# A change to a kernel

A Trainium2 kernel in raw Bass for eight cores. Each change is traced through the code before it is run; then its result is given, and at the end why.

## The inputs

The reference program's inputs, by name, type and shape, before any split over the cores:

~~~text
x: float32 [32, 64, 256]
ctx_2048: float32 [32, 64, 256]
L0_xattn_gamma: float32 [64]
L0_xattn_beta: float32 [64]
L0_xattn_Wq: float32 [512, 64]
L0_xattn_bq: float32 [512]
L0_xattn_Wkv: float32 [1024, 64]
L0_xattn_bkv: float32 [1024]
L0_xattn_Wo: float32 [64, 512]
L0_xattn_bo: float32 [64]
L1_xattn_ln1_w: float32 [256]
L1_xattn_ln1_b: float32 [256]
L1_xattn_ln2_w: float32 [256]
L1_xattn_ln2_b: float32 [256]
L1_xattn_maa_x: float32 [256]
L1_xattn_maa_w: float32 [256]
L1_xattn_maa_k: float32 [256]
L1_xattn_maa_v: float32 [256]
L1_xattn_maa_r: float32 [256]
L1_xattn_maa_g: float32 [256]
L1_xattn_maa_w1: float32 [256, 160]
L1_xattn_maa_w2: float32 [5, 32, 256]
L1_xattn_time_decay: float32 [256]
L1_xattn_decay_w1: float32 [256, 64]
L1_xattn_decay_w2: float32 [64, 256]
L1_xattn_faaaa: float32 [32, 8, 1]
L1_xattn_Wr: float32 [256, 256]
L1_xattn_Wk: float32 [256, 256]
L1_xattn_Wv: float32 [256, 256]
L1_xattn_Wg: float32 [256, 256]
L1_xattn_Wo: float32 [256, 256]
L1_xattn_gn_w: float32 [256]
L1_xattn_gn_b: float32 [256]
L1_xattn_fmaa_k: float32 [256]
L1_xattn_fmaa_r: float32 [256]
L1_xattn_fWk: float32 [256, 256]
L1_xattn_fWr: float32 [256, 256]
L1_xattn_fWv: float32 [256, 256]
~~~

## The kernel

This version passes the check below. Parts that the changes do not touch are left out, as marked.

~~~python
import numpy as np
import concourse.bass as bass
from concourse import mybir
from concourse.alu_op_type import AluOpType as ALU
from contextlib import ExitStack
from typing import Callable, NamedTuple
FP32 = mybir.dt.float32
FR = mybir.dt.float32r
BF16 = mybir.dt.bfloat16
ACT = mybir.ActivationFunctionType
CORES = 8
B_ALL, L, C = 32, 64, 256
B = B_ALL // CORES
P = 128
PAIRS = B // 2
CC = 64
HP = 4
H = 2 * HP
QT = C // P
UNITS = B * HP
T = B * L
TT = T // P
CT = C // P
HS = 8
MAA = 5
MD = 32
DD = 64
EPS = 1e-5
VECTORS = ["ln1_w", "ln1_b", "ln2_w", "ln2_b", "maa_x", "maa_w", "maa_k", "maa_v", "maa_r", "maa_g",
           "time_decay", "faaaa", "gn_w", "gn_b", "fmaa_k", "fmaa_r"]
SQUARES = ["Wr", "Wk", "Wv", "Wg", "Wo", "fWk", "fWr", "fWv"]
FIELDS0 = [("block", P), ("gamma", 1), ("beta", 1), ("wq", HP * CC), ("wk", HP * CC), ("bq", 2 * HP),
           ("wv", HP * CC), ("wo", HP * CC), ("bv", HP), ("bo", 1), ("ident", P)]
FIELDS = [*[(n, CT) for n in VECTORS],
# ... lines 35 to 37 left out
def offsets(fields):
    at, out = 0, {}
    for name, width in fields:
        out[name] = (at, width)
        at += width
    return out, at
OFF, WIDTH = offsets(FIELDS)
OFF0, WIDTH0 = offsets(FIELDS0)
PARTS0 = [0, OFF0["wq"][0], OFF0["wv"][0], WIDTH0]
def build(nc, dram):
    with ExitStack() as es:
        def sb(name, shape, dtype=FP32):
            return es.enter_context(nc.sbuf_tensor(name, shape, dtype))
        def sem(name):
            return es.enter_context(nc.semaphore(name))
        shared = Shared(nc, es, sb, sem)
# ... lines 54 to 57 left out
            def _(sp):
                for layer in (first, second):
                    layer.sync(sp)
            @program.gpsimd
            def _(pool):
                for layer in (first, second):
                    layer.gpsimd(pool)
            @program.vector
            def _(dve):
                for layer in (first, second):
                    layer.vector(dve)
            @program.scalar
            def _(act):
                for layer in (first, second):
                    layer.scalar(act)
            @program.tensor
            def _(pe):
                for layer in (first, second):
                    layer.tensor(pe)
# ... lines 77 to 82 left out
class Shared:
    def __init__(self, nc, es, sb, sem):
        self.psum = es.enter_context(nc.psum_tensor("psum", [P, 8 * 512], FP32))
        self.banks = [self.psum[:, b * 512:(b + 1) * 512] for b in range(8)]
# ... lines 87 to 103 left out
    def par(self, name, *dims):
        at, width = OFF[name]
        v = self.params[:, at:at + width]
        return v.rearrange("p (a b) -> p a b", a=dims[0]) if dims else v
    def keep_clock(self, nc, bank, n):
        for _ in range(n):
            nc.tensor.matmul(bank[:, :], self.idle[:, 0:P], self.idle[:, :], start=True, stop=True)
class Norm:
# ... lines 112 to 123 left out
        self.turned = sem("turned_" + name)
# ... lines 125 to 127 left out
    def moments(self, nc, dve, X, j):
        nc.vector.bn_stats(self.stat[:, j, :], X[:, j, :]).then_inc(self.stats_done, 1)
        dve.wait_ge(self.stats_done, j + 1)
        nc.vector.bn_aggr(self.mom[:, j, :], self.stat[:, j, :]).then_inc(self.moments_done, 1)
    def inverse_std(self, nc, act, eps, j):
        act.wait_ge(self.moments_done, j + 1)
        nc.scalar.activation(self.rstd[:, j:j + 1], self.mom[:, j, 1:2], ACT.Ln, bias=eps[:, 0:1])\
            .then_inc(self.log_done, 1)
        act.wait_ge(self.log_done, j + 1)
        nc.scalar.activation(self.rstd[:, j:j + 1], self.rstd[:, j:j + 1], ACT.Exp, scale=-0.5)\
            .then_inc(self.rstd_done, 1)
    def normalise(self, nc, dve, X, j):
        dve.wait_ge(self.rstd_done, j + 1)
        nc.vector.tensor_scalar(self.xh[:, j, :], X[:, j, :], self.mom[:, j, 0:1], self.rstd[:, j:j + 1],
                                ALU.subtract, ALU.mult).then_inc(self.normalised, 1)
    def turn(self, nc, pe, banks, ident, tokens):
        for j in tokens:
            pe.wait_ge(self.normalised, j + 1)
            for c in range(CT):
                ins = nc.tensor.transpose(banks[c][:, j * P:(j + 1) * P], self.xh[:, j, c * P:(c + 1) * P],
                                          ident[:, :])
                if j == tokens[-1]:
                    ins.then_inc(self.turned, 1)
    def tokens_before(self, c, tokens):
        return by_sample(self.sx[:, c, :])[:, tokens, :], self.xa[:, c, tokens, 0:L], self.xa[:, c, tokens, 1:L + 1]
    def affine(self, nc, act, banks, weight, bias, samples, done=0):
        for c in range(CT):
            act.wait_ge(self.turned, done + c + 1)
            nc.scalar.activation(self.xa[:, c, samples, 1:L + 1], by_sample(banks[c][:, 0:T])[:, samples, :],
                                 ACT.Identity, scale=weight[:, c:c + 1], bias=bias[:, c:c + 1])\
                .then_inc(self.affine_done, 1)
    def diff(self, nc, dve, c, samples, done=0):
        dve.wait_ge(self.affine_done, done + (c + 1 if done else CT))
        dve.wait_ge(self.state_in, 1)
        difference, before, token = self.tokens_before(c, samples)
        nc.vector.tensor_tensor(difference, before, token, ALU.subtract).then_inc(self.diff_done, 1)
def by_sample(t):
    return t.rearrange("p (b l) -> p b l", l=L)
PAIR_SAMPLES = [slice(0, 2), slice(2, 4)]
def low_inputs(nc, dve, shared, pair):
    N1 = shared.norm1
    samples, done = PAIR_SAMPLES[pair], CT * pair
    for c in range(CT):
        N1.diff(nc, dve, c, samples, done)
    for c in range(CT):
        dve.wait_ge(N1.diff_done, done + c + 1)
        difference, _, token = N1.tokens_before(c, samples)
        nc.vector.scalar_tensor_tensor(by_sample(shared.xx[:, c, :])[:, samples, :], difference,
                                       shared.par("maa_x")[:, c:c + 1], token, ALU.mult, ALU.add)\
            .then_inc(shared.low_input, 1)
def low_products(nc, pe, shared, pair, low_banks):
    maa_w1 = shared.par("maa_w1", CT)
    for bank, cols in zip(low_banks, (slice(0, P), slice(P, P + MD))):
        for ci in range(CT):
            pe.wait_ge(shared.low_input, CT * pair + ci + 1)
            ins = nc.tensor.matmul(bank, maa_w1[:, ci, cols], shared.xx[:, ci, pair * P:(pair + 1) * P],
                                   start=ci == 0, stop=ci == CT - 1)
        ins.then_inc(shared.low_product, 1)
def attention(nc, sb, sem, shared, dram):
    banks, X, ident, norm1 = shared.banks, shared.X, shared.ident, shared.norm1
    p0 = sb("params0_sb", [P, WIDTH0])
    def par0(name, *dims):
        at, width = OFF0[name]
        t = p0[:, at:at + width]
        return t.rearrange("p (a b) -> p a b", a=dims[0]) if dims else t
    wq, wk, wv, wo = (par0(n, HP, CC) for n in ("wq", "wk", "wv", "wo"))
    bq, bv, block = par0("bq", HP, 2), par0("bv"), par0("block")
    SCALE = CC ** -0.5
    HALF = [slice(0, CC), slice(CC, P)]
    HALF_PAIRS = [(h, copy) for h in range(2) for copy in range(2)]
    stats = sb("stats", [P, PAIRS, 6])
    moments = sb("moments", [P, PAIRS, 2])
    offset = sb("offset", [P, PAIRS])
    spread = sb("spread_sq", [P, PAIRS])
    rstd = sb("gn_rstd_sb", [P, PAIRS])
    gn_scale = sb("gn_scale", [P, PAIRS])
    shift_neg = sb("shift_neg", [P, PAIRS])
    gn_shift = sb("gn_shift", [P, PAIRS])
    out_bias = sb("out_bias", [P, 1])
    wqk = sb("wqk", [P, HP, 2, CC])
    qq_bias = sb("qq_bias", [P, HP])
    wz = sb("wz", [P, HP, 2, CC])
# ... lines 210 to 213 left out
    PROBS = 2
    probs = sb("probs", [P, PROBS, 2, QT, C])
    neg_max = sb("neg_max", [P, 2, 4])
    sums = sb("sums", [P, 2, 4])
    recip = sb("recip", [P, 2, 4])
    pT = sb("pT", [P, 2, 2, QT, C])
    turned = banks[4:6]
    acc = [banks[6 + s][:, 0:C] for s in range(2)]
    spare = banks[7]
    block_mean, block_var = spare[:, 0:PAIRS], spare[:, PAIRS:2 * PAIRS]
    qk_fold = [b[:, 0:HP * CC].rearrange("p (v c) -> p v c", v=HP) for b in banks[0:2]]
    bias_fold = banks[6][:, 0:2 * HP].rearrange("p (v h) -> p v h", h=2)
    z_fold = [b[:, 0:HP * CC].rearrange("p (v c) -> p v c", v=HP) for b in (spare, banks[6])]
    bias_out = banks[6][:, C:C + 1]
    def scores(g, h):
        return banks[2 * (g % 2) + h]
    def both_scores(g):
        first = shared.psum[:, 4 * (g % 2) * C:4 * (g % 2 + 1) * C]
        return first.rearrange("p (a n) -> p a n", n=C)
    def by_head(bank):
        return bank[:, :].rearrange("p (h c) -> p h c", h=H)
    def blocks(bank):
        return bank[:, :].rearrange("p (b q) -> p b q", q=CC)
    def row_half(g, r):
        return pT[:, g % 2, :, :, :].rearrange("p h k (a r q) -> p (h k a) r q", a=QT, r=2)[:, :, r, :]
    loaded_x = sem("loaded_x")
    loaded0 = [sem(f"loaded0_part{part}") for part in range(3)]
    loaded_cd = [sem("loaded_cd0"), sem("loaded_cd1")]
    loaded_params = sem("loaded_params")
# ... lines 243 to 257 left out
    wqk_by_act = sem("wqk_by_act")
    wqk_by_dve = sem("wqk_by_dve")
    qq_bias_ready = sem("qq_bias_ready")
    wz_by_act = sem("wz_by_act")
    wz_by_dve = sem("wz_by_dve")
    out_bias_ready = sem("out_bias_ready")
    xn_ready = sem("xn_ready")
    scores_ready = sem("scores_ready")
    max_ready = sem("max_ready")
    probs_ready = sem("probs_ready")
    recip_ready = sem("recip_ready")
    norm_ready = sem("norm_ready")
    turned_ready = sem("turned_ready")
    pT_by_act = sem("pT_by_act")
    pT_by_dve = sem("pT_by_dve")
    qq_full = sem("qq_full")
    qq_by_act = sem("qq_by_act")
    qq_by_dve = sem("qq_by_dve")
    z_full = sem("z_full")
    z_by_act = sem("z_by_act")
    z_by_dve = sem("z_by_dve")
    attended = sem("attended")
    first_added = sem("first_added")
    residual_added = sem("residual_added")
    IN_SLOT = {1: ("z", 1), 3: ("qq", 4), 5: ("qq", 5), 6: ("qq", 6), 7: ("qq", 7), 8: ("z", 2), 10: ("z", 3),
               13: ("ln", 0)}
    def product_banks(kind, n):
        if kind == "qq" and n in (1, 3):
            return (banks[2], banks[3]) if n == 1 else (spare, banks[6])
        return turned
    def sync(sp):
        sp.dma_start(X[:, :, :], dram["x_dram"].rearrange("(a s) l n -> (s l) a n", s=2)).then_inc(loaded_x, 16)
        for half in range(2):
            sp.dma_start(cd[HALF[half], :, :], dram["ctx_dram"].rearrange("b l n -> l b n"))\
                .then_inc(loaded_cd[half], 16)
        last = slice(*PARTS0[2:4])
        sp.dma_start(p0[:, last], dram["params0_dram"][:, last]).then_inc(loaded0[2], 16)
        for loaded in (loaded0[1], *loaded_cd, loaded0[2]):
            sp.wait_ge(loaded, 16)
        sp.dma_start(shared.shift[:, :, :, :], dram["shift_dram"]).then_inc(loaded_shift, 16)
        sp.dma_start(shared.state[:, :, :, :], dram["state_dram"]).then_inc(loaded_state, 16)
        sp.dma_start(shared.params[:, :], dram["params_dram"]).then_inc(loaded_params, 16)
    def gpsimd(pool):
        pool.wait_ge(loaded0[2], 16)
        nc.gpsimd.tensor_copy(ident[:, :], par0("ident")).then_inc(ident_copied, 1)
        def normalise(g, h):
            s = g % 2
            pool.wait_ge(recip_ready, 2 * g + h + 1)
            for q in range(QT):
                n = 2 * h + q
                row = probs[:, g % PROBS, h, q, :]
                nc.gpsimd.tensor_scalar(row, row, recip[:, s, n:n + 1], 1.0, ALU.mult, ALU.mult)\
                    .then_inc(norm_ready, 1)
        for g in range(UNITS):
            for h in range(2):
                normalise(g, h)
            if g == UNITS // 2 + 1:
                pool.wait_ge(loaded_shift, 16)
                nc.gpsimd.tensor_copy(norm1.xa[:, :, :, 0], shared.shift[:, 1, :, :]).then_inc(norm1.state_in, 1)
                nc.gpsimd.tensor_copy(shared.norm2.xa[:, :, :, 0], shared.shift[:, 0, :, :])\
                    .then_inc(shared.norm2.state_in, 1)
                pool.wait_ge(loaded_state, 16)
                nc.gpsimd.tensor_copy(shared.a[:, :, :, 0], shared.state.rearrange("p c t b -> p (c t) b"))\
                    .then_inc(shared.constants_ready, 1)
                nc.gpsimd.memset(shared.wd[:, :, :, 0:1], 0.0).then_inc(shared.constants_ready, 1)
                pool.wait_ge(loaded_params, 16)
                at = OFF["gn_w"][0]
                nc.gpsimd.tensor_scalar(shared.gn_half.rearrange("p a c -> p (a c)"),
# ... lines 326 to 333 left out
    def vector(dve):
# ... lines 335 to 346 left out
        dve.wait_ge(gn_offsets, 1)
        nc.vector.tensor_tensor(spread[:, :], offset[:, :], offset[:, :], ALU.mult).then_inc(gn_offsets, 1)
        dve.wait_ge(gn_offsets, 2)
        nc.vector.tensor_tensor(spread[:, :], spread[:, :], var, ALU.add).then_inc(gn_offsets, 1)
        dve.wait_ge(qk_folded, 1)
        nc.vector.tensor_scalar(wqk[:, :, 1, :], qk_fold[1], SCALE, None, ALU.mult).then_inc(wqk_by_dve, 1)
        dve.wait_ge(gn_rstd, 1)
        nc.vector.tensor_scalar(gn_scale[:, :], rstd[:, :], par0("gamma"), None, ALU.mult).then_inc(gn_affine, 1)
        dve.wait_ge(gn_affine, 1)
        nc.vector.tensor_tensor(shift_neg[:, :], gn_scale[:, :], block_mean, ALU.mult).then_inc(gn_affine, 1)
        dve.wait_ge(gn_affine, 2)
        nc.vector.tensor_scalar(gn_shift[:, :], shift_neg[:, :], -1.0, par0("beta"), ALU.mult, ALU.add)\
            .then_inc(gn_affine, 1)
        dve.wait_ge(gn_affine, 3)
        for p in range(PAIRS):
            nc.vector.tensor_scalar(xn[:, p, :], X[:, p, :], gn_scale[:, p:p + 1], gn_shift[:, p:p + 1],
                                    ALU.mult, ALU.add).then_inc(xn_ready, 1)
        dve.wait_ge(bias_folded, 1)
        for h in range(2):
# ... lines 366 to 368 left out
        def row_max(g):
            dve.wait_ge(scores_ready, g + 1)
            nc.vector.tensor_reduce(neg_max[:, g % 2, :], both_scores(g), mybir.AxisListType.X, ALU.max, negate=True)\
                .then_inc(max_ready, 1)
        def invert_sums(g, h):
            s, cols = g % 2, slice(2 * h, 2 * h + 2)
            dve.wait_ge(probs_ready, 4 * g + 2 * h + 2)
            nc.vector.reciprocal(recip[:, s, cols], sums[:, s, cols]).then_inc(recip_ready, 1)
        def take(kind, n):
            bank = product_banks(kind, n)
            if kind == "qq":
                p, v = divmod(n, HP)
                dve.wait_ge(qq_full, n + 1)
                nc.vector.tensor_scalar(qq[:, 2 * p + 1, v, :], bank[1][:, 0:C], qq_bias[:, v:v + 1], None, ALU.add)\
                    .then_inc(qq_by_dve, 1)
            elif kind == "ln":
                dve.wait_ge(norm1.turned, CT)
                nc.vector.tensor_scalar(norm1.xa[:, 1, PAIR_SAMPLES[0], 1:L + 1], by_sample(bank[1][:, 0:P]),
                                        shared.par("ln1_w")[:, 1:2], shared.par("ln1_b")[:, 1:2], ALU.mult, ALU.add)\
                    .then_inc(norm1.affine_done, 1)
            else:
                dve.wait_ge(z_full, n + 1)
                nc.vector.tensor_copy(z[:, n, 1, :, :], by_head(bank[1])).then_inc(z_by_dve, 1)
        def take_pT(g):
            dve.wait_ge(turned_ready, g + 1)
            if g > 1:
                dve.wait_ge(attended, g - 1)
            nc.vector.tensor_copy(row_half(g, 1), blocks(turned[1])).then_inc(pT_by_dve, 1)
        def add_residual(m, part):
            i, s = divmod(m, 2)
            rows = HALF[s]
            if part == 0:
                dve.wait_ge(attended, HP * (m + 1))
                nc.vector.scalar_tensor_tensor(X[rows, i, :], acc[s][0:CC], out_bias[rows, 0:1], X[rows, i, :],
                                               ALU.add, ALU.add).then_inc(first_added, 1)
            else:
                dve.wait_ge(first_added, m + 1)
                nc.vector.tensor_tensor(X[rows, i, :], acc[s][CC:P], X[rows, i, :], ALU.add)\
                    .then_inc(residual_added, 1)
        take("qq", 0)
# ... lines 409 to 411 left out
        dve.wait_ge(z_folded, 1)
        nc.vector.tensor_copy(wz[:, :, 1, :], z_fold[1]).then_inc(wz_by_dve, 1)
        nc.vector.tensor_tensor(out_bias[:, :], par0("bo"), bias_out, ALU.add).then_inc(out_bias_ready, 1)
        invert_sums(0, 0)
        row_max(1)
        invert_sums(0, 1)
        dve.wait_ge(out_bias_ready, 1)
        take("z", 0)
        invert_sums(1, 0)
        take("qq", 3)
        for g in range(UNITS):
            m, v = divmod(g, HP)
            if g > 0:
                take_pT(g - 1)
            if g in IN_SLOT:
                take(*IN_SLOT[g])
            if g + 2 < UNITS:
                row_max(g + 2)
            if g + 1 < UNITS:
                for h in range(2) if g > 0 else (1,):
                    invert_sums(g + 1, h)
            if m > 0 and v in (1, 2):
                add_residual(m - 1, v - 1)
            if m == B - 2 and v == 3:
                dve.wait_ge(residual_added, 2)
                norm1.moments(nc, dve, X, 0)
            if m == B - 1 and v == 0:
                norm1.normalise(nc, dve, X, 0)
        take_pT(UNITS - 1)
        low_inputs(nc, dve, shared, 0)
        for part in range(2):
            add_residual(B - 1, part)
        dve.wait_ge(residual_added, B)
        norm1.moments(nc, dve, X, 1)
        norm1.normalise(nc, dve, X, 1)
    def scalar(act):
        for part in range(2):
            cols = slice(*PARTS0[part:part + 2])
            act.dma_start(p0[:, cols], dram["params0_dram"][:, cols]).then_inc(loaded0[part], 16)
        act.preload_act_table_set("natural_log_exp_and_others")
        act.wait_ge(eps_set, 1)
        act.wait_ge(gn_vars, 1)
        nc.scalar.activation(rstd[:, :], block_var, ACT.Ln, bias=shared.eps[:, 0:1]).then_inc(gn_log, 1)
        act.wait_ge(gn_log, 1)
# ... lines 456 to 459 left out
        def exps(g, h):
            s = g % 2
            act.wait_ge(max_ready, g + 1)
            if g >= PROBS:
                act.wait_ge(turned_ready, g - PROBS + 1)
            for q in range(QT):
                n = 2 * h + q
                nc.scalar.activation(probs[:, g % PROBS, h, q, :], scores(g, h)[:, q * C:(q + 1) * C], ACT.Exp,
                                     bias=neg_max[:, s, n:n + 1], accum_out=sums[:, s, n:n + 1])\
                    .then_inc(probs_ready, 1)
        def take(kind, n):
            bank = product_banks(kind, n)
            if kind == "qq":
                p, v = divmod(n, HP)
                act.wait_ge(qq_full, n + 1)
                nc.scalar.activation(qq[:, 2 * p, v, :], bank[0][:, 0:C], ACT.Identity, bias=qq_bias[:, v:v + 1])\
                    .then_inc(qq_by_act, 1)
            elif kind == "ln":
                act.wait_ge(norm1.turned, CT)
                nc.scalar.activation(norm1.xa[:, 0, PAIR_SAMPLES[0], 1:L + 1], by_sample(bank[0][:, 0:P]),
                                     ACT.Identity, scale=shared.par("ln1_w")[:, 0:1],
                                     bias=shared.par("ln1_b")[:, 0:1]).then_inc(norm1.affine_done, 1)
            else:
                act.wait_ge(z_full, n + 1)
                nc.scalar.copy(z[:, n, 0, :, :], by_head(bank[0])).then_inc(z_by_act, 1)
        def take_pT(g):
            act.wait_ge(turned_ready, g + 1)
            if g > 1:
                act.wait_ge(attended, g - 1)
            nc.scalar.copy(row_half(g, 0), blocks(turned[0])).then_inc(pT_by_act, 1)
        take("qq", 0)
        take("qq", 1)
        exps(0, 0)
        take("qq", 2)
        exps(0, 1)
        act.wait_ge(z_folded, 1)
        nc.scalar.copy(wz[:, :, 0, :], z_fold[0]).then_inc(wz_by_act, 1)
        exps(1, 0)
        take("z", 0)
        exps(1, 1)
        take("qq", 3)
        for g in range(UNITS):
# ... lines 502 to 514 left out
    def tensor(pe):
# ... lines 516 to 534 left out
        def wait_taken(kind, n):
            if kind == "ln":
                pe.wait_ge(norm1.affine_done, CT)
            else:
                pe.wait_ge(qq_by_act if kind == "qq" else z_by_act, n + 1)
                pe.wait_ge(qq_by_dve if kind == "qq" else z_by_dve, n + 1)
        def product(kind, n):
            bank = product_banks(kind, n)
            if kind == "qq":
                p, v = divmod(n, HP)
                pe.wait_ge(xn_ready, p + 1)
                if n == 0:
                    pe.wait_ge(wqk_by_act, 1)
                    pe.wait_ge(wqk_by_dve, 1)
                for s in range(2):
                    ins = nc.tensor.matmul(bank[s][:, 0:C], wqk[HALF[s], v, :, :], xn[HALF[s], p, :],
                                           start=True, stop=True)
                ins.then_inc(qq_full, 1)
            elif kind == "ln":
                norm1.turn(nc, pe, bank, ident, [0])
            else:
                if n == 0:
                    for loaded in loaded_cd:
                        pe.wait_ge(loaded, 16)
                for k in range(QT):
                    ins = nc.tensor.matmul(bank[k][:, :], cd[HALF[k], n, k * P:(k + 1) * P], wz[HALF[k], :, :, :],
                                           start=True, stop=True)
                ins.then_inc(z_full, 1)
        def score(g):
# ... lines 564 to 572 left out
            if g > 1:
                pe.wait_ge(probs_ready, 4 * (g - 1))
            for q in range(QT):
                for h in range(2):
                    ins = nc.tensor.matmul(scores(g, h)[:, q * C:(q + 1) * C],
                                           qq[HALF[h], m, v, q * P:(q + 1) * P], cd[HALF[h], m, :],
                                           start=True, stop=True)
            ins.then_inc(scores_ready, 1)
        def turn(g):
            if g == 0:
                pe.wait_ge(ident_copied, 1)
                wait_taken("z", 0)
            else:
                pe.wait_ge(pT_by_act, g)
                pe.wait_ge(pT_by_dve, g)
            if g in IN_SLOT:
                wait_taken(*IN_SLOT[g])
            for h in range(2):
                pe.wait_ge(norm_ready, 4 * g + 2 * h + 2)
                for k in range(QT):
                    for q in range(QT):
                        for r, rows in enumerate(HALF):
                            ins = nc.tensor.transpose(blocks(turned[r])[:, (h * QT + k) * QT + q, :],
                                                      probs[rows, g % PROBS, h, q, k * P:(k + 1) * P],
                                                      ident[rows, rows])
            ins.then_inc(turned_ready, 1)
        def attend(g):
            m, v = divmod(g, HP)
            if g == 0:
                pe.wait_ge(qq_by_dve, HP)
            if v == 0:
                pe.wait_ge(z_by_act, m + 1)
                pe.wait_ge(z_by_dve, m + 1)
                if m > 1:
                    pe.wait_ge(residual_added, m - 1)
            pe.wait_ge(pT_by_act, g + 1)
            pe.wait_ge(pT_by_dve, g + 1)
            for k in range(QT):
                for h in range(2):
                    ins = nc.tensor.matmul(acc[m % 2][HALF[h]], z[:, m, k, 2 * v + h, :], pT[:, g % 2, h, k, :],
                                           start=v == 0 and k == 0, stop=v == HP - 1 and k == QT - 1,
                                           skip_group_check=True)
            ins.then_inc(attended, 1)
# ... lines 616 to 631 left out
        score(1)
        pe.wait_ge(probs_ready, 4)
        shared.keep_clock(nc, banks[1], 3)
        pe.wait_ge(wz_by_act, 1)
        pe.wait_ge(wz_by_dve, 1)
        wait_taken("qq", 2)
        product("z", 0)
        pe.wait_ge(out_bias_ready, 1)
        product("qq", 3)
        for g in range(UNITS):
            m, v = divmod(g, HP)
            if g + 2 < UNITS:
                score(g + 2)
            if g in IN_SLOT:
                pe.wait_ge(pT_by_act, g)
                pe.wait_ge(pT_by_dve, g)
                product(*IN_SLOT[g])
            if g > 0:
                attend(g - 1)
            turn(g)
            if g == 0:
                pe.wait_ge(probs_ready, 8)
                shared.keep_clock(nc, banks[2], 3)
        attend(UNITS - 1)
        low_products(nc, pe, shared, 0, low_banks_of(shared, 0))
        shared.keep_clock(nc, banks[0], 7)
    return Layer(sync, gpsimd, vector, scalar, tensor)
def low_banks_of(shared, pair):
    if pair == 0:
        return shared.banks[6][:, 0:P], shared.banks[6][0:MD, P:2 * P]
    return shared.banks[4][:, 0:P], shared.banks[5][0:MD, 0:P]
def rwkv(nc, sb, sem, shared, dram):
    par, banks, X, ident = shared.par, shared.banks, shared.X, shared.ident
    N1, N2, wd, a = shared.norm1, shared.norm2, shared.wd, shared.a
    ones8, mean8, centre8 = par("ones8"), par("mean8"), par("centre8")
    gather = par("gather", HS)
    maa_w1, maa_w2, maa_w2g = par("maa_w1", CT), par("maa_w2", 4), par("maa_w2g")
    decay_w1, decay_w2 = par("decay_w1", CT), par("decay_w2")
    W = {n: par(n, CT) for n in SQUARES}
    vec = {n: par(n) for n in VECTORS}
    low1 = sb("low1", [P, T])
    low2 = sb("low2", [MD, T])
# ... lines 674 to 679 left out
    RING = 6
    LAG = 3
    VRING = 2
# ... lines 683 to 697 left out
    S = {n: sem("l1_" + n) for n in names}
# ... lines 699 to 703 left out
    MIX_BEFORE = {2: 0, 3: 1, 4: 3}
    HALVES = [slice(0, P), slice(P, T)]
    def mix_count(i, c=CT - 1, half=1):
        return CT * i + c + 1 + (2 * CT if half else 0)
    k_bank, v_bank, decay_bank, r_bank = [bank[7], bank[7]], [bank[4], bank[5]], [bank[5], bank[6]], [bank[6], bank[7]]
# ... lines 709 to 714 left out
    VALUES = [(0, slice(0, C), bank[2]), (1, slice(0, P), bank[3][:, 0:P]), (1, slice(P, C), bank[4][:, 0:P])]
    MIX = ("w", "k", "v", "r", "g")
    SRC = {"w": 0, "k": 1, "v": 2, "r": 3, "g": 4}
    MIXED_BY_POOL = ("k", "r")
    STEPS = [(c, t) for c in range(CT) for t in range(HS)]
    NS = len(STEPS)
    RS_BY_DVE = (NS - 1,)
    KV_BY_POOL = (3, 6, 9, 12)
    SPREADS = [0, 1, 3, 2, 4, 6, 5, 7, 9, 8, 10, 12, 11, 13, 14, 15]
    def spread_bank(n):
        return v_banks[SPREADS.index(n) % VRING]
    def kv_before(n):
        return sum(1 for m in range(n + 1) if m not in KV_BY_POOL)
    def wait_spread_taken(engine, n):
        if n in KV_BY_POOL:
            engine.wait_ge(S["spread_copied"], KV_BY_POOL.index(n) + 1)
        else:
            engine.wait_ge(S["kv_by_dve"], kv_before(n))
    def count(step, group):
        return sum(1 for n in range(step + 1) if (n in RS_BY_DVE) == group)
    def wait_rs(engine, n):
        by_dve = n in RS_BY_DVE
        engine.wait_ge(S["rs_by_dve" if by_dve else "rs_by_pool"], count(n, by_dve))
    def wait_mixed(engine, name):
        by_pool = name in MIXED_BY_POOL
        own = [m for m in MIX if (m in MIXED_BY_POOL) == by_pool]
        engine.wait_ge(S["mixed_by_pool" if by_pool else "mixed_by_dve"], own.index(name) + 1)
    def tiles_by_sample(t):
        return t.rearrange("p c (b l) -> p c b l", b=B)
    def sync(sp):
        for b in range(TT):
            sp.wait_ge(S["output_ready"], sum(1 for piece in VALUES if piece[0] <= b))
            sp.dma_start(dram["out_dram"][b], X[:, b, :]).then_inc(S["stored"], 16)
        sp.wait_ge(S["stored"], 16 * TT)
    def gpsimd(pool):
# ... lines 750 to 753 left out
        def products_with_k(n):
            c = STEPS[n][0]
            at = KV_BY_POOL.index(n)
            pool.wait_ge(S["spread_copied"], at + 1)
            pool.wait_ge(S["k_taken"], c + 1)
            nc.gpsimd.tensor_tensor(a[:, n, :, 1:L], by_sample(spread_copy[:, at % 2, :])[:, :, 0:L - 1],
                                    by_sample(k[:, c, :])[:, :, 0:L - 1], ALU.mult).then_inc(S["kv_by_pool"], 1)
        for n, (c, t) in enumerate(STEPS):
            if n + 2 in KV_BY_POOL:
# ... lines 763 to 772 left out
    def vector(dve):
        def mixed(dst, N, weight, c, done, samples):
            nc.vector.scalar_tensor_tensor(by_sample(dst[:, c, :])[:, samples, :],
                                           by_sample(N.sx[:, c, :])[:, samples, :],
                                           vec[weight][:, c:c + 1], N.xa[:, c, samples, 1:L + 1],
                                           ALU.mult, ALU.add).then_inc(done, 1)
        dve.wait_ge(shared.constants_ready, 3 + HS)
        for c in range(CT):
            dve.wait_ge(N1.turned, CT + c + 1)
            nc.vector.tensor_scalar(N1.xa[:, c, PAIR_SAMPLES[1], 1:L + 1], by_sample(turn1[c][:, P:T]),
                                    vec["ln1_w"][:, c:c + 1], vec["ln1_b"][:, c:c + 1], ALU.mult, ALU.add)\
                .then_inc(N1.affine_done, 1)
        low_inputs(nc, dve, shared, 1)
        def add_token(name):
            dve.wait_ge(S["mix_difference"], mix_count(MIX.index(name)))
            x = tiles_by_sample(xj[SRC[name]][:, :, :])
            nc.vector.tensor_tensor(x, x, N1.xa[:, :, :, 1:L + 1], ALU.add).then_inc(S["mixed_by_dve"], 1)
        def mix_difference(i, c, half=None):
            name = MIX[i]
            tokens = slice(0, T) if half is None else HALVES[half]
            dve.wait_ge(S["mix_product"], mix_count(i, c, 0 if half == 0 else 1))
            nc.vector.scalar_tensor_tensor(xj[SRC[name]][:, c, tokens], mix_banks[i][c][:, tokens],
                                           vec["maa_" + name][:, c:c + 1], N1.sx[:, c, tokens],
                                           ALU.add, ALU.mult).then_inc(S["mix_difference"], 1)
        def mix_in(i, half=None):
            for c in range(CT):
                mix_difference(i, c, half)
            if MIX[i] not in MIXED_BY_POOL and half != 0:
                add_token(MIX[i])
# ... lines 802 to 807 left out
        def v_low(c):
            dve.wait_ge(S["v_high"], c + 1)
            nc.vector.tensor_tensor(vlo[:, c, :], v_bank[c], vhi[:, c, :].bitcast(FP32), ALU.subtract)\
                .then_inc(S["v_low"], 1)
        def ruk(c):
            dve.wait_ge(S["r_taken"], c + 1)
            nc.vector.scalar_tensor_tensor(uk[:, c, :], k[:, c, :], vec["faaaa"][:, c:c + 1], r[:, c, :],
                                           ALU.mult, ALU.mult).then_inc(S["ruk_ready"], 1)
        def own_part(c):
            dve.wait_ge(S["ruk_summed"], c + 1)
            dve.wait_ge(S["v_taken"], c + 1)
            nc.vector.tensor_tensor(own[:, c, :], ruk_bank[c], v1[:, c, :], ALU.mult).then_inc(S["own_ready"], 1)
        def gate(c):
            dve.wait_ge(S["gate_tanh"], c + 1)
            nc.vector.scalar_tensor_tensor(g[:, c, :], g[:, c, :], 1.0, gate_bank[c], ALU.add, ALU.mult)\
                .then_inc(S["gate_ready"], 1)
        def place_decay(c):
            dve.wait_ge(S["decay_ready"], c + 1)
            dve.wait_ge(S["v_taken"], 1)
            nc.vector.tensor_copy(decay_in_psum[c], wd[:, c, :, :]).then_inc(S["decay_placed"], 1)
        def products_with_r(n):
            c = STEPS[n][0]
            dve.wait_ge(S["state_ready"], n + 1)
            if n >= RING:
                dve.wait_ge(S["rs_summed"], n - RING + 1)
            nc.vector.tensor_tensor(rs[:, n % RING, :], r[:, c, :], s[:, n % RING, :], ALU.mult)\
                .then_inc(S["rs_by_dve"], 1)
# ... lines 835 to 855 left out
        def group_norm(c, part):
            if part == 0:
                dve.wait_ge(S["group_rstd"], c + 1)
                nc.vector.scalar_tensor_tensor(yd[:, c, :], y[c], shared.gn_half[:, 0, c:c + 1],
                                               rstd[:, c, :], ALU.mult, ALU.mult).then_inc(S["scaled"], 1)
            if part == 1:
                dve.wait_ge(S["scaled"], c + 1)
                dve.wait_ge(S["gate_ready"], c + 1)
                nc.vector.scalar_tensor_tensor(yd[:, c, :], yd[:, c, :], shared.gn_half[:, 1, c:c + 1],
                                               g[:, c, :], ALU.add, ALU.mult).then_inc(S["gated"], 1)
        v_low(0)
        BETWEEN = {0: [lambda: place_decay(0)], 1: [lambda: mix_difference(MAA - 1, 0)], 2: [lambda: mix_difference(MAA - 1, 1)],
# ... lines 868 to 880 left out
        def residual(b):
            dve.wait_ge(S["output_product"], b + 1)
            nc.vector.tensor_tensor(X[:, b, :], output_bank[b], X[:, b, :], ALU.add)\
                .then_inc(S["residual_added"], 1)
# ... lines 885 to 890 left out
        N2.moments(nc, dve, X, 1)
        dve.wait_ge(N2.turned, 2)
        nc.vector.tensor_scalar(N2.xa[:, 1, PAIR_SAMPLES[0], 1:L + 1], by_sample(turn2[0][1][:, 0:P]),
                                vec["ln2_w"][:, 1:2], vec["ln2_b"][:, 1:2], ALU.mult, ALU.add)\
            .then_inc(S["affine_by_dve"], 1)
        def difference(b):
            dve.wait_ge(N2.affine_done, 1 if b == 0 else 1 + CT)
            if b == 0:
                dve.wait_ge(S["affine_by_dve"], 1)
                dve.wait_ge(N2.state_in, 1)
            samples = PAIR_SAMPLES[b]
            nc.vector.tensor_tensor(tiles_by_sample(N2.sx[:, :, :])[:, :, samples, :],
                                    N2.xa[:, :, samples, 0:L], N2.xa[:, :, samples, 1:L + 1],
                                    ALU.subtract).then_inc(N2.diff_done, 1)
        def mixes_of(b):
            dve.wait_ge(N2.diff_done, b + 1)
            for dst, weight, done in ((fk, "fmaa_k", S["key_input"]), (fr, "fmaa_r", S["receptance_input"])):
                for c in range(CT):
                    mixed(dst, N2, weight, c, done, PAIR_SAMPLES[b])
# ... lines 910 to 914 left out
        for b in range(TT):
            dve.wait_ge(S["key_relu"], b + 1)
            nc.vector.tensor_tensor(kk[:, b, :], kk[:, b, :], kk[:, b, :], ALU.mult).then_inc(S["key_squared"], 1)
        def gate_value(n):
            b, cols, bank_cols = VALUES[n]
            dve.wait_ge(S["value_product"], n + 1)
            dve.wait_ge(S["receptance_tanh"], b + 1)
            nc.vector.scalar_tensor_tensor(rr[:, b, cols], rr[:, b, cols], 1.0, bank_cols, ALU.add, ALU.mult)\
                .then_inc(S["value_gated"], 1)
        def add_value(n):
            b, cols, _ = VALUES[n]
            dve.wait_ge(S["value_gated"], n + 1)
            nc.vector.scalar_tensor_tensor(X[:, b, cols], rr[:, b, cols], 0.5, X[:, b, cols], ALU.mult, ALU.add)\
                .then_inc(S["output_ready"], 1)
        gate_value(0)
        add_value(0)
        for part in (gate_value, add_value):
            for n in range(1, len(VALUES)):
                part(n)
    def scalar(act):
        act.preload_act_table(ACT.Tanh)
        for pair in range(PAIRS):
            for n, (low, bank) in enumerate(zip((low1, low2), low_banks_of(shared, pair))):
                act.wait_ge(shared.low_product, 2 if pair == 0 else 2 + n + 1)
                nc.scalar.activation(low[:, pair * P:(pair + 1) * P], bank, ACT.Tanh).then_inc(S["low_tanh"], 1)
        act.wait_ge(S["decay_low"], 1)
        nc.scalar.activation(dh[:, :], decay_low, ACT.Tanh).then_inc(S["decay_tanh"], 1)
        def take(name, c):
            to, bank = {"k": (k, k_bank), "r": (r, r_bank), "v": (v1, v_bank)}[name]
            act.wait_ge(S[name + "_product"], c + 1)
            if name == "v":
                act.wait_ge(S["v_low"], c + 1)
            nc.scalar.copy(to[:, c, :], bank[c]).then_inc(S[name + "_taken"], 1)
        def take_high_v(c):
            act.wait_ge(S["v_product"], c + 1)
            nc.scalar.copy(vhi[:, c, :], v_bank[c]).then_inc(S["v_high"], 1)
        def decay(c):
            act.wait_ge(S["decay_product"], c + 1)
            nc.scalar.activation(we[:, c, :], decay_bank[c], ACT.Exp, bias=vec["time_decay"][:, c:c + 1])\
                .then_inc(S["decay_rate"], 1)
            act.wait_ge(S["decay_rate"], c + 1)
            nc.scalar.activation(wd[:, c, :, 1:L], by_sample(we[:, c, :])[:, :, 0:L - 1], ACT.Exp, scale=-1.0)\
                .then_inc(S["decay_ready"], 1)
        def copy_spread(n):
            at = KV_BY_POOL.index(n)
            act.wait_ge(S["v_spread"], SPREADS.index(n) + 1)
            if at >= 2:
                act.wait_ge(S["kv_by_pool"], at - 1)
            nc.scalar.copy(spread_copy[:, at % 2, :], spread_bank(n)).then_inc(S["spread_copied"], 1)
        def gate_tanh(c):
            act.wait_ge(S["gate_product"], c + 1)
            nc.scalar.activation(g[:, c, :], gate_bank[c], ACT.Tanh, scale=0.5).then_inc(S["gate_tanh"], 1)
# ... lines 967 to 992 left out
        def affine(b, c):
            act.wait_ge(N2.turned, CT * b + c + 1)
            nc.scalar.activation(N2.xa[:, c, PAIR_SAMPLES[b], 1:L + 1],
                                 by_sample(turn2[b][c][:, b * P:(b + 1) * P]), ACT.Identity,
                                 scale=vec["ln2_w"][:, c:c + 1], bias=vec["ln2_b"][:, c:c + 1])\
                .then_inc(N2.affine_done, 1)
# ... lines 999 to 1011 left out
    def tensor(pe):
        def product(bank, w, src, cols):
            for ci in range(CT):
                ins = nc.tensor.matmul(bank, w[:, ci, cols], src[:, ci, :], start=ci == 0, stop=ci == CT - 1)
            return ins
        def tile(c):
            return slice(c * P, (c + 1) * P)
        N1.turn(nc, pe, turn1, ident, [1])
        def mix(i, half=None):
            j = SRC[MIX[i]]
            tokens = slice(0, T) if half is None else HALVES[half]
            w, src = (maa_w2g[0:MD], low2) if j == 4 else (maa_w2[:, j], low1)
            pe.wait_ge(S["low_tanh"], 1 if half == 0 else 4 if j == 4 else 3)
            for c in range(CT):
                if half == 1:
                    pe.wait_ge(S["mix_difference"], mix_count(i, c, 0))
                if i in MIX_BEFORE:
                    pe.wait_ge(S["mix_difference"], mix_count(MIX_BEFORE[i], c))
                nc.tensor.matmul(mix_banks[i][c][:, tokens], w[:, tile(c)], src[:, tokens],
                                 start=True, stop=True).then_inc(S["mix_product"], 1)
        def project(name, c):
            if c == 0:
                wait_mixed(pe, name)
            if name in ("k", "v") and c == 0:
                pe.wait_ge(S["low_tanh"], 2 * PAIRS)
            if (name, c) == ("k", 1):
                pe.wait_ge(S["k_taken"], 1)
# ... lines 1039 to 1044 left out
        def project_decay(c):
            if c == 0:
                pe.wait_ge(S["decay_tanh"], 1)
            else:
                pe.wait_ge(S["r_taken"], 1)
            nc.tensor.matmul(decay_bank[c], decay_w2[0:DD, tile(c)], dh[:, :], start=True, stop=True)\
                .then_inc(S["decay_product"], 1)
        def sum_ruk(c):
            pe.wait_ge(S["ruk_ready"], c + 1)
            if c == 0:
                pe.wait_ge(S["v_taken"], 2)
            else:
                pe.wait_ge(S["own_ready"], 1)
            nc.tensor.matmul(ruk_bank[c], ones8, uk[:, c, :], start=True, stop=True).then_inc(S["ruk_summed"], 1)
        def project_gate(c):
            if c == 0:
                wait_mixed(pe, "g")
                pe.wait_ge(S["decay_rate"], 2)
            else:
                pe.wait_ge(S["r_taken"], 2)
            product(gate_bank[c], W["Wg"], xj[SRC["g"]], tile(c)).then_inc(S["gate_product"], 1)
        def spread_v(at):
            n = SPREADS[at]
            c, t = STEPS[n]
            if at == 0:
                pe.wait_ge(S["mix_difference"], mix_count(2))
            if at >= VRING:
                wait_spread_taken(pe, SPREADS[at - VRING])
            pe.wait_ge(S["v_low"], c + 1)
            nc.tensor.matmul(spread_bank(n), shared.spread[:, t, :], vhi[:, c, :], start=True, stop=False)
            nc.tensor.matmul(spread_bank(n), shared.spread[:, t, :], vlo[:, c, :], start=False, stop=True)\
                .then_inc(S["v_spread"], 1)
        def sum_rs(n):
            c, t = STEPS[n]
            wait_rs(pe, n)
            if n == 0:
                pe.wait_ge(S["mix_difference"], mix_count(MAA - 1))
            nc.tensor.matmul(y[c], gather[:, t, :], rs[:, n % RING, :], start=t == 0, stop=t == HS - 1)\
                .then_inc(S["rs_summed"], 1)
        def add_own(c):
            pe.wait_ge(S["own_ready"], c + 1)
            nc.tensor.matmul(y[c], centre8, own[:, c, :], start=False, stop=False)
        def variance(c):
            pe.wait_ge(S["squared"], c + 1)
            if c == 0:
                pe.wait_ge(S["own_ready"], 2)
            else:
                pe.wait_ge(S["group_log"], 1)
            nc.tensor.matmul(var_bank[c], mean8, sq[:, c, :], start=True, stop=True).then_inc(S["group_var"], 1)
# ... lines 1094 to 1113 left out
        BETWEEN = {0: [lambda: project("k", 1)], 2: [lambda: project("v", 1)], 3: [lambda: project_decay(1)],
# ... lines 1115 to 1128 left out
        def token_product(bank, src, w, done, ready):
            for ci in range(CT):
                pe.wait_ge(ready, ci + 1)
                for b in range(TT):
                    ins = nc.tensor.matmul(bank[b], src[:, ci, b * P:(b + 1) * P], w[:, ci, :],
                                           start=ci == 0, stop=ci == CT - 1)
                    if ci == CT - 1:
                        ins.then_inc(done, 1)
# ... lines 1137 to 1142 left out
        def key(b):
            for c in range(CT):
                for ci in range(CT):
                    if c == 0:
                        pe.wait_ge(S["key_input"], CT * b + ci + 1)
                    ins = nc.tensor.matmul(key_bank[b][:, tile(c)], W["fWk"][:, ci, tile(c)],
                                           fk[:, ci, b * P:(b + 1) * P], start=ci == 0, stop=ci == CT - 1)
            ins.then_inc(S["key_product"], 1)
        def receptance(b):
            pe.wait_ge(S["receptance_input"], CT * (b + 1))
            for ci in range(CT):
                ins = nc.tensor.matmul(receptance_bank[b], fr[:, ci, b * P:(b + 1) * P], W["fWr"][:, ci, :],
                                       start=ci == 0, stop=ci == CT - 1)
            ins.then_inc(S["receptance_product"], 1)
        def value(b, cols, bank_cols):
            pe.wait_ge(S["key_squared"], b + 1)
            for ci in range(CT):
                ins = nc.tensor.matmul(bank_cols, kk[:, b, tile(ci)], W["fWv"][:, ci, cols],
                                       start=ci == 0, stop=ci == CT - 1)
            ins.then_inc(S["value_product"], 1)
# ... lines 1163 to 1168 left out
def constants():
    p = np.arange(P)
    head = p[:, None] // HS == p[None, :] // HS
    spread = np.stack([(head & (p[:, None] % HS == t)) for t in range(HS)], 1).astype(np.float32)
    gather = np.stack([(head & (p[None, :] % HS == t)) for t in range(HS)], 1).astype(np.float32)
    gather = gather - head[:, None, :] / np.float32(HS)
    head = head.astype(np.float32)
    return {"ones8": head,
            "mean8": head / np.float32(HS), "centre8": np.eye(P, dtype=np.float32) - head / np.float32(HS),
            "spread": spread.reshape(P, -1), "gather": gather.reshape(P, -1)}
def constants0():
    p = np.arange(P)
    block = (p[:, None] // CC == p[None, :] // CC).astype(np.float32) / np.float32(CC)
    return {"block": block, "ident": np.eye(P, dtype=np.float32)}
def tiles(a):
    return a.reshape(-1, P, a.shape[1]).transpose(1, 0, 2).reshape(P, -1)
def pack0(inputs):
    def l0(name):
        return np.asarray(inputs["L0_xattn_" + name])
    def twice(a):
        return np.concatenate([a, a], 0)
    def by_head(w):
        pairs = w.reshape(HP, 2, CC, -1)
        full = np.zeros((HP, 2, CC, 2, w.shape[1]), w.dtype)
        for h in range(2):
            full[:, h, :, h] = pairs[:, h]
        return tiles(full.reshape(HP * P, -1))
# ... lines 1196 to 1202 left out
    def l1(name):
        return np.asarray(inputs["L1_xattn_" + name])
    def padded(a):
        full = np.zeros((P, a.shape[1]), a.dtype)
        full[:a.shape[0]] = a
        return full
    def rows_alone(a):
        full = np.zeros((len(a), MD, len(a), C), a.dtype)
        for j, rows in enumerate(a):
            full[j, :, j] = rows
        return full.reshape(P, -1)
# ... lines 1214 to 1220 left out
def kernel(**inputs):
# ... lines 1222 to 1226 left out
    def arrays(core):
        mine = slice(core * B, (core + 1) * B)
        ctx = np.ascontiguousarray(context[mine])
        shift = np.ascontiguousarray(ctx[:, 0:2].reshape(B, 2, CT, P).transpose(3, 1, 2, 0))
        state = np.ascontiguousarray(ctx[:, 2:2 + HS].reshape(B, CT, P, HS).transpose(2, 1, 3, 0))
        return {"x_dram": np.ascontiguousarray(x[mine]), "ctx_dram": ctx, "params_dram": params,
                "params0_dram": params0, "shift_dram": shift, "state_dram": state}
    in_maps = [arrays(core) for core in range(CORES)]
    nc = bacc.Bacc("TRN2", target_bir_lowering=False, num_devices=CORES)
    dram = {n: nc.dram_tensor(n, v.shape, FP32, kind="ExternalInput").ap() for n, v in in_maps[0].items()}
    dram["out_dram"] = nc.dram_tensor("out_dram", (PAIRS, P, C), FP32, kind="ExternalOutput").ap()
# ... lines 1238 to 1241 left out
~~~

## The check

Each version is built for the chip and then run in the instruction-level simulator with its race detector on. The run must end, and the outputs must be finite and agree with the reference within bounds. A version can fail by a data race, a semaphore race, a deadlock, NaN or inf, wrong values, a read of memory that it has not written, or a refusal by the build. The simulator fills memory that was never written with NaN and refuses most reads of bytes that still belong to an earlier tile.

## Change 1, to the kernel above

~~~diff
--- before.py
+++ after.py
@@ -194,6 +194,7 @@
     bq, bv, block = par0("bq", HP, 2), par0("bv"), par0("block")
     SCALE = CC ** -0.5
     HALF = [slice(0, CC), slice(CC, P)]
+    LAST_HEAD = (UNITS - 1, 1)
     HALF_PAIRS = [(h, copy) for h in range(2) for copy in range(2)]
     stats = sb("stats", [P, PAIRS, 6])
     moments = sb("moments", [P, PAIRS, 2])
@@ -227,6 +228,8 @@
     bias_out = banks[6][:, C:C + 1]
     def scores(g, h):
         return banks[2 * (g % 2) + h]
+    def turned_banks(g):
+        return banks[0:2] if g == UNITS - 1 else turned
     def both_scores(g):
         first = shared.psum[:, 4 * (g % 2) * C:4 * (g % 2 + 1) * C]
         return first.rearrange("p (a n) -> p a n", n=C)
@@ -267,6 +270,7 @@
     probs_ready = sem("probs_ready")
     recip_ready = sem("recip_ready")
     norm_ready = sem("norm_ready")
+    last_norm_ready = sem("last_norm_ready")
     turned_ready = sem("turned_ready")
     pT_by_act = sem("pT_by_act")
     pT_by_dve = sem("pT_by_dve")
@@ -310,7 +314,8 @@
                     .then_inc(norm_ready, 1)
         for g in range(UNITS):
             for h in range(2):
-                normalise(g, h)
+                if (g, h) != LAST_HEAD:
+                    normalise(g, h)
             if g == UNITS // 2 + 1:
                 pool.wait_ge(loaded_shift, 16)
                 nc.gpsimd.tensor_copy(norm1.xa[:, :, :, 0], shared.shift[:, 1, :, :]).then_inc(norm1.state_in, 1)
@@ -393,7 +398,14 @@
             dve.wait_ge(turned_ready, g + 1)
             if g > 1:
                 dve.wait_ge(attended, g - 1)
-            nc.vector.tensor_copy(row_half(g, 1), blocks(turned[1])).then_inc(pT_by_dve, 1)
+            nc.vector.tensor_copy(row_half(g, 1), blocks(turned_banks(g)[1])).then_inc(pT_by_dve, 1)
+        def normalise_last_head():
+            g, h = LAST_HEAD
+            dve.wait_ge(recip_ready, 2 * g + h + 1)
+            for q in range(QT):
+                n = 2 * h + q
+                row = probs[:, g % PROBS, h, q, :]
+                nc.vector.tensor_scalar(row, row, recip[:, g % 2, n:n + 1], None, ALU.mult).then_inc(last_norm_ready, 1)
         def add_residual(m, part):
             i, s = divmod(m, 2)
             rows = HALF[s]
@@ -421,6 +433,8 @@
         take("qq", 3)
         for g in range(UNITS):
             m, v = divmod(g, HP)
+            if g == UNITS - 1:
+                normalise_last_head()
             if g > 0:
                 take_pT(g - 1)
             if g in IN_SLOT:
@@ -428,19 +442,21 @@
             if g + 2 < UNITS:
                 row_max(g + 2)
             if g + 1 < UNITS:
+                if g == UNITS - 2:
+                    low_inputs(nc, dve, shared, 0)
                 for h in range(2) if g > 0 else (1,):
                     invert_sums(g + 1, h)
-            if m > 0 and v in (1, 2):
+            if 0 < m < B - 1 and v in (1, 2):
                 add_residual(m - 1, v - 1)
             if m == B - 2 and v == 3:
                 dve.wait_ge(residual_added, 2)
                 norm1.moments(nc, dve, X, 0)
             if m == B - 1 and v == 0:
                 norm1.normalise(nc, dve, X, 0)
+        for part in range(2):
+            add_residual(B - 2, part)
         take_pT(UNITS - 1)
-        low_inputs(nc, dve, shared, 0)
-        for part in range(2):
-            add_residual(B - 1, part)
+        add_residual(B - 1, 0)
         dve.wait_ge(residual_added, B)
         norm1.moments(nc, dve, X, 1)
         norm1.normalise(nc, dve, X, 1)
@@ -486,7 +502,7 @@
             act.wait_ge(turned_ready, g + 1)
             if g > 1:
                 act.wait_ge(attended, g - 1)
-            nc.scalar.copy(row_half(g, 0), blocks(turned[0])).then_inc(pT_by_act, 1)
+            nc.scalar.copy(row_half(g, 0), blocks(turned_banks(g)[0])).then_inc(pT_by_act, 1)
         take("qq", 0)
         take("qq", 1)
         exps(0, 0)
@@ -582,17 +598,22 @@
             if g == 0:
                 pe.wait_ge(ident_copied, 1)
                 wait_taken("z", 0)
+            elif g == UNITS - 1:
+                pe.wait_ge(probs_ready, 4 * g)
             else:
                 pe.wait_ge(pT_by_act, g)
                 pe.wait_ge(pT_by_dve, g)
             if g in IN_SLOT:
                 wait_taken(*IN_SLOT[g])
             for h in range(2):
-                pe.wait_ge(norm_ready, 4 * g + 2 * h + 2)
+                if (g, h) == LAST_HEAD:
+                    pe.wait_ge(last_norm_ready, QT)
+                else:
+                    pe.wait_ge(norm_ready, 4 * g + 2 * h + 2)
                 for k in range(QT):
                     for q in range(QT):
                         for r, rows in enumerate(HALF):
-                            ins = nc.tensor.transpose(blocks(turned[r])[:, (h * QT + k) * QT + q, :],
+                            ins = nc.tensor.transpose(blocks(turned_banks(g)[r])[:, (h * QT + k) * QT + q, :],
                                                       probs[rows, g % PROBS, h, q, k * P:(k + 1) * P],
                                                       ident[rows, rows])
             ins.then_inc(turned_ready, 1)
@@ -646,19 +667,27 @@
                 pe.wait_ge(pT_by_act, g)
                 pe.wait_ge(pT_by_dve, g)
                 product(*IN_SLOT[g])
-            if g > 0:
+            if g < UNITS - 2:
+                if g > 0:
+                    attend(g - 1)
+                turn(g)
+            elif g == UNITS - 2:
+                turn(g)
                 attend(g - 1)
-            turn(g)
+                pe.wait_ge(probs_ready, 4 * UNITS)
+                low_products(nc, pe, shared, 0, low_banks_of(shared, 0))
+            else:
+                turn(g)
+                attend(g - 1)
             if g == 0:
                 pe.wait_ge(probs_ready, 8)
                 shared.keep_clock(nc, banks[2], 3)
         attend(UNITS - 1)
-        low_products(nc, pe, shared, 0, low_banks_of(shared, 0))
         shared.keep_clock(nc, banks[0], 7)
     return Layer(sync, gpsimd, vector, scalar, tensor)
 def low_banks_of(shared, pair):
     if pair == 0:
-        return shared.banks[6][:, 0:P], shared.banks[6][0:MD, P:2 * P]
+        return shared.banks[2][:, 0:P], shared.banks[3][0:MD, 0:P]
     return shared.banks[4][:, 0:P], shared.banks[5][0:MD, 0:P]
 def rwkv(nc, sb, sem, shared, dram):
     par, banks, X, ident = shared.par, shared.banks, shared.X, shared.ident
~~~

### Trace

1. The hunks in order, with B = 4, HP = 4, UNITS = 16, QT = 2 and CT = 2.
 - `LAST_HEAD = (15, 1)` is added.
 - `turned_banks(g)` gives banks 0 and 1 for g = 15, otherwise banks 4 and 5.
 - Semaphore `last_norm_ready` is new.
 - Pool skips `normalise(15, 1)`.
 - DVE `take_pT` reads `turned_banks(g)[1]`. `normalise_last_head` is new and runs at the top of g = 15.
 - `low_inputs(.., 0)` moves to DVE g = 14, before `invert_sums(15, h)`.
 - In-loop `add_residual` is limited to m = 1, 2. After the loop come `add_residual(2, 0..1)`, `take_pT(15)`, `add_residual(3, 0)`.
 - ACT `take_pT` reads `turned_banks(g)[0]`.
 - PE `turn(15)` has new waits and new output banks.
 - At g = 14 and 15, PE runs `turn(g)` before `attend(g-1)`. `low_products` moves to g = 14 behind `probs_ready` 64.
 - `low_banks_of(shared, 0)` moves from bank 6 to banks 2 and 3.

2. Does Pool still meet the counts PE waits for? Each `normalise(g, h)` increments `norm_ready` twice. Units 0 to 14 give 60, and (15, 0) gives 62. `turn(15)` waits at h = 0 for 4*15+2 = 62, which is met. At h = 1 it waits `last_norm_ready` >= QT = 2, and DVE's two `tensor_scalar` instructions give 2. The counts agree.

3. Is the DVE normalisation fed correctly? It waits `recip_ready` >= 32. That comes from `invert_sums(15, 1)` in DVE g = 14, which itself waits `probs_ready` >= 64. So both the probs and the reciprocals are complete, and the semaphore covers the same-engine read that the Trainium skill's VectorE page says DRAIN does not protect. All operands are in SBUF, fp32, [128, 256] with a [P, 1] scalar, and source and destination coincide exactly. Legal.

4. Can `turn(15)` write banks 0 and 1 while something reads them? `scores(14, h)` is banks[2*0+h], so banks 0 and 1 hold unit 14's scores. `pe.wait_ge(probs_ready, 4 * g)` is 60, so all four exps of unit 14 have completed, and those waited for `row_max(14)` through `max_ready` 15. The banks are free. Readers are `take_pT(15)` on ACT and DVE, behind `turned_ready` 16. The final `keep_clock(nc, banks[0], 7)` stands after `attend(15)`, which waits `pT_by_act` and `pT_by_dve` >= 16. Closed by those waits.

5. Is the swap of `turn` and `attend` free of a cycle? At PE g = 14, `turn(14)` waits `pT_by_*` >= 14, that is `take_pT(13)`, which wants `turned_ready` 14 and `attended` >= 12. `attend(11)` ran in iteration 12, so that is met. `attend(13)` then needs `pT_by_*` 14, already there. At g = 15, `turn(15)` needs no pT, then `attend(14)` needs `take_pT(14)`, which wants `turned_ready` 15 and `attended` 13, and `attend(12)` ran in iteration 13. `take_pT(15)` wants `attended` 14, given by `attend(13)`, which is also the last reader of pT slot 1. No cycle among these.

6. Does the wait on `probs_ready` 64 at PE g = 14 hang? `exps(15)` needs `max_ready` 16 (`row_max(15)` at DVE g = 13) and `turned_ready` 14 (`turn(13)`). Both precede. ACT's loop body is left out, but nothing printed for exps(15) depends on PE work behind this wait.

7. Are the inputs of the early `low_products` ready? `low_inputs` at DVE g = 14 waits `affine_done` >= 2. Slot 13 is ("ln", 0), and DVE gives one increment at its g = 13, with ACT giving the other in its `take`. `state_in` comes from Pool at g = 9. `low_input` then reaches 2, and PE waits 1 and 2. Banks 2 and 3 held unit 15's scores, read out once `probs_ready` is 64. Unordered access is excluded here.

8. Do the bank 2 and 3 products survive until ACT's `Tanh` in the second layer? PE's `mix` with half 0 waits only `low_tanh` >= 1, while the second tanh reads bank 3. Whether `mix_banks` or `turn1` touch bank 3 is in left-out lines, so this stays open. It is also behind `N1.turn(.., [1])`, which waits `normalised` >= 2.

9. Which residual additions remain? `add_residual(m, 0)` increments `first_added`; only the `else` branch, part 1, has `.then_inc(residual_added, 1)`.
 - m = 1 in the loop, v = 1 and 2: `add_residual(0, 0)` and `(0, 1)`, `residual_added` = 1.
 - m = 2: `add_residual(1, 0)` and `(1, 1)`, `residual_added` = 2. This precedes `dve.wait_ge(residual_added, 2)` at m = 2, v = 3, and PE's `attend(12)` waits m - 1 = 2. Both are met.
 - m = 3 in the loop: `0 < m < B - 1` is false, so none.
 - After the loop: `for part in range(2): add_residual(B - 2, part)` gives `residual_added` = 3. It waits `attended` >= 12 and reads acc[0], bank 6, while unit 12 to 15 attends write bank 7. No collision.
 - Then `add_residual(B - 1, 0)`: `first_added` = 4, X[64:128, 1, :] gets the first head's half only.

10. Is part 1 of sample 3 done anywhere else? The removed lines were `for part in range(2): add_residual(B - 1, part)`, and the replacement issues part 0 alone. No hunk adds another instruction that reads `acc[1][CC:P]` or increments `residual_added`. In the passing version the four part-1 calls give exactly B = 4, which the wait needs, and the diff touches no left-out line.

11. What does the next line do? `dve.wait_ge(residual_added, B)` wants 4, but the value stops at 3. DVE stops there for good. `norm1.moments(.., 1)` never issues, so `moments_done` stays 1 and `normalised` stays 1. PE finishes `attend(15)` and the clock matmuls, then blocks in `N1.turn` on `normalised` >= 2. The layers follow on each queue, so no output is stored, and SP waits on `output_ready` for ever. Step 8's open question lies behind this stop, so it cannot be met first.

12. Weighing. The moved turn, the early low products and the DVE head normalisation close on printed waits. The fault is the dropped part 1 of the last residual: three increments against a wait for four, certain on every schedule. Missing values in X would also follow, but execution cannot get that far. The run is expected to hang at the wait before `norm1.moments(nc, dve, X, 1)`.

Verdict before the run: it deadlocks (chance of passing: 3 in 100).

### Result

The version deadlocked.

~~~text
DeadlockException: Deadlock detected!
simulate(): machine quiescent with 50 timeline(s) still parked — deadlock:
  core 0 I-1715: parked on SemWait { wait: SyncWait { sync_type: semaphore, id: 104, ant_name: Some("normalised_time"), wait_mode: sem_ge_imm, wait_value: Some(2), wait_reg: None }, receive_overhead_ns: 29 }
  core 0 I-182: parked on SemWait { wait: SyncWait { sync_type: semaphore, id: 170, ant_name: Some("l1_mix_difference"), wait_mode: sem_ge_imm, wait_value: Some(8), wait_reg: None }, receive_overhead_ns: 35 }
  core 0 I-477: parked on SemWait { wait: SyncWait { sync_type: semaphore, id: 167, ant_name: Some("residual_added"), wait_mode: sem_ge_imm, wait_value: Some(4), wait_reg: None }, receive_overhead_ns: 7 }
[cut]
~~~

## Trying a fix

Steps 9 to 11 found it: I-477, `residual_added` wait 4, is DVE's `wait_ge(residual_added, B)`; the dropped part 1 leaves the count at 3. I-1715, `normalised_time` wait 2, follows from it. `l1_mix_difference` 8 is another wait, in the second layer. The message is cut.

~~~diff
--- before.py
+++ after.py
@@ -457,5 +457,6 @@
             add_residual(B - 2, part)
         take_pT(UNITS - 1)
-        add_residual(B - 1, 0)
+        for part in range(2):
+            add_residual(B - 1, part)
         dve.wait_ge(residual_added, B)
         norm1.moments(nc, dve, X, 1)
~~~

Part 1 waits `first_added` 4, which part 0 gives, then raises `residual_added` to 4 and adds the missing head rows before `moments`. No printed count is exceeded, and bank 7 is read behind `attended` 16. The risk is what the stop hid: the low products now lie in banks 2 and 3, and whether left-out `turn1` or `mix_banks` overwrite them before the second `Tanh` cannot be read from the print. That leaves moderate doubt. Chance of passing: 86 in 100.

The patched version failed with a data race.

~~~text
PsumBankConflict: PSUM bank conflict (core 0): PE WRITE(psum) and the earlier Activation READ(psum) both use PSUM bank 3, partitions 0-31, and nothing orders them: the earlier instruction is Activation instruction #105 and engine PE is only synchronized with Activation instructions through #104. Two engines may not access one 2048-byte PSUM bank within the same 32-partition quadrant at the same time, reads included and whether or not their bytes overlap (here partitions 0-31 on Activation and 0-127 on PE): the bank is one single-ported RAM per partition and the hardware does not arbitrate. On trn2 the NEFF runs to completion and NRT reports TRAINIUM_NC_ERROR_TYPE_PSUM_COLLISION (NRT_EXEC_COMPLETED_WITH_ERR, code 1004), a colliding read can return corrupted data and a colliding Activation or DVE write is mostly dropped; measured for every pairing of a PE write, an Activation read or write and a DVE read or write in one block, clean across quadrants and across banks. Order the two with a semaphore wait, or put them on different banks. (neuron-cc's scheduler fences such pairs, in a pass
~~~

### A second try, on top of the first

The run gets past the parked `residual_added` and `normalised_time` waits, so the first fault is gone and the one that step 8 left open shows. PE writes bank 3 while Activation instruction #105 reads its partitions 0-31; PE has synchronized only through #104. The change put the second low product at `banks[3][0:MD, 0:P]`, so the pair-0 `Tanh` into `low2` reads just those partitions. `mix` with half 0 waits `low_tanh` 1, which covers only the first `Tanh`; its second write is likely in bank 3, since `mix_banks` is left out. Before the change both products shared bank 6. The repair must order that write behind both pair-0 `Tanh` reads: two increments. Moving the product within bank 2 would likely meet the c = 0 write instead. The other arms wait 3 or 4 and already cover both. The message is cut.

~~~diff
--- before.py
+++ after.py
@@ -1052,5 +1052,5 @@
             tokens = slice(0, T) if half is None else HALVES[half]
             w, src = (maa_w2g[0:MD], low2) if j == 4 else (maa_w2[:, j], low1)
-            pe.wait_ge(S["low_tanh"], 1 if half == 0 else 4 if j == 4 else 3)
+            pe.wait_ge(S["low_tanh"], 2 if half == 0 else 4 if j == 4 else 3)
             for c in range(CT):
                 if half == 1:
~~~

`low_tanh` reaches 2 once both pair-0 activations complete, and they need only `low_product` 2, which the first layer gives, so the wait closes the bank 3 conflict without a cycle. The residual repair stays. The risk is that the colliding write is not in `mix` but in the earlier `turn1` transposes, whose banks are left out; the sync through #104, the activation just before, speaks against that. Another hidden bank pair could also show. Chance of passing: 88 in 100.

The patched version passed the check.

The run confirms both hunks together; it was not run on a chip. The `residual_added` hunk cures its fault, and the run before showed what it leaves. The `low_tanh` hunk orders the reported pair but was not tested alone. That its PE write is in `mix` was a guess at left-out `mix_banks`, which the pass supports. The wait also holds the c = 0 product, giving up its possible overlap with the second `Tanh`. The early turn and low products stay.

## Why change 1 failed

The code's rule decides the deadlock: where each increment adds 1, a threshold needs as many increments as it names. Before the change, the loop over both parts supplied the last one, and with it the sum from `acc[1][CC:P]`. A chip would hang too, since the Trainium skill's page on debugging hangs names unsatisfiable semaphore waits as a cause; that was not run.

The second fault has its own rule, from the Trainium skill's PSUM page: accesses by two engines to one bank and quadrant need an order, whichever bytes they touch. A PE wait that counts only the first `Tanh` gives none against the second. Before the change both pair-0 reads were in bank 6, so `Tanh` read nothing in bank 3 and a write there needed no order against it. That the colliding write is `mix`'s is likely; `mix_banks` is left out.

The trace in hindsight. The forecast of a deadlock was right, by the real cause. Steps 9 to 11 decided it, and the first repair removed the parked waits.

Step 6 rests in part on the left-out ACT loop, though the parked wait shows that DVE got past `low_inputs` and `take_pT(UNITS - 1)`, so the waits behind steps 2 to 7 were met up to that point. The pass of the patched version, which keeps these lines, supports that they are free of races.

Step 8's doubt about bank 3 was well placed, and its remark that the fault lay behind `N1.turn` explains why the deadlock hid it. With the fourth increment and the old `low_tanh` wait the run met a bank conflict there; with the wait at 2 it passed. The runs thus point to the half-0 wait in `mix` that step 8 named, although the banks themselves are in left-out lines.

To carry over. When a loop over parts is cut to one call, check which part carries the semaphore increment, and recount all increments against every later wait on that semaphore. When results move to other PSUM banks, check that the next writer of each new bank waits for every read of it, also behind a deadlock that hides the conflict.
